# A change to a kernel

A Trainium2 kernel in raw Bass. Each change is traced through the code before it is run; then its result is given, and at the end why.

## The inputs

The reference program's inputs, by name, type and shape:

~~~text
x: float32 [4, 64, 128, 128]
L0_conv_fg_w1: float32 [16, 64]
L0_conv_fg_w2: float32 [64, 16]
L0_conv_q_w: float32 [64, 64]
L0_conv_q_b: float32 [64]
L0_conv_sr1_w: float32 [64, 64, 8, 8]
L0_conv_sr1_b: float32 [64]
L0_conv_ln1_g: float32 [64]
L0_conv_ln1_b: float32 [64]
L0_conv_kv1_w: float32 [64, 128]
L0_conv_kv1_b: float32 [128]
L0_conv_sr2_w: float32 [64, 64, 16, 16]
L0_conv_sr2_b: float32 [64]
L0_conv_ln2_g: float32 [64]
L0_conv_ln2_b: float32 [64]
L0_conv_kv2_w: float32 [64, 128]
L0_conv_kv2_b: float32 [128]
L0_conv_dw_w: float32 [64, 1, 3, 3]
L0_conv_proj_w: float32 [64, 64]
L0_conv_proj_b: float32 [64]
L1_conv_gn1_w: float32 [64]
L1_conv_gn1_b: float32 [64]
L1_conv_afno_w1: float32 [2, 4, 16, 16]
L1_conv_afno_b1: float32 [2, 4, 16]
L1_conv_afno_w2: float32 [2, 4, 16, 16]
L1_conv_afno_b2: float32 [2, 4, 16]
L1_conv_gn2_w: float32 [64]
L1_conv_gn2_b: float32 [64]
L1_conv_fe_w: float32 [64, 64]
L1_conv_fe_b: float32 [64]
L1_conv_g1_w: float32 [128, 64]
L1_conv_g1_b: float32 [128]
L1_conv_bn1_g: float32 [128]
L1_conv_bn1_b: float32 [128]
L1_conv_bn1_rm: float32 [128]
L1_conv_bn1_rv: float32 [128]
L1_conv_ca_w1: float32 [8, 128]
L1_conv_ca_b1: float32 [8]
L1_conv_ca_w2: float32 [128, 8]
L1_conv_ca_b2: float32 [128]
L1_conv_g2_w: float32 [64, 128]
L1_conv_g2_b: float32 [64]
L1_conv_bn2_g: float32 [64]
L1_conv_bn2_b: float32 [64]
L1_conv_bn2_rm: float32 [64]
L1_conv_bn2_rv: float32 [64]
L1_conv_g3_w: float32 [16, 64]
L1_conv_g3_b: float32 [16]
L1_conv_shared_w: float32 [2, 64, 64]
L1_conv_shared_b: float32 [2, 64]
L1_conv_expert_w: float32 [16, 64, 64]
L1_conv_expert_b: float32 [16, 64]
L2_conv_w1: float32 [64, 64, 20, 20]
L3_conv_spa_in_w: float32 [256, 64]
L3_conv_spa_conv_w: float32 [128, 1, 4]
L3_conv_spa_conv_b: float32 [128]
L3_conv_spa_xproj_w: float32 [36, 128]
L3_conv_spa_dt_w: float32 [128, 4]
L3_conv_spa_dt_b: float32 [128]
L3_conv_spa_A_log: float32 [128, 16]
L3_conv_spa_D: float32 [128]
L3_conv_spa_out_w: float32 [64, 128]
L3_conv_spe_in_w: float32 [32, 8]
L3_conv_spe_conv_w: float32 [16, 1, 4]
L3_conv_spe_conv_b: float32 [16]
L3_conv_spe_xproj_w: float32 [33, 16]
L3_conv_spe_dt_w: float32 [16, 1]
L3_conv_spe_dt_b: float32 [16]
L3_conv_spe_A_log: float32 [16, 16]
L3_conv_spe_D: float32 [16]
L3_conv_spe_out_w: float32 [8, 16]
L3_conv_spa_gn_w: float32 [64]
L3_conv_spa_gn_b: float32 [64]
L3_conv_spe_gn_w: float32 [64]
L3_conv_spe_gn_b: float32 [64]
L3_conv_att_w: float32 [2]
~~~

## The kernel

This version passes the check below. Parts that the changes do not touch are left out, as marked.

~~~python
import math
from contextlib import ExitStack
import numpy as np
import concourse.bass as bass
from concourse import mybir
F32 = mybir.dt.float32
BF16 = mybir.dt.bfloat16
ALU = mybir.AluOpType
ACT = mybir.ActivationFunctionType
AX = mybir.AxisListType
B, C, H, W = 4, 64, 128, 128
WF = W // 2 + 1
HW = H * W
# ... lines 14 to 16 left out
class Stage:
# ... lines 18 to 24 left out
        for sem in self.numbers:
# ... lines 26 to 28 left out
    def sb(self, name, shape, dt=F32):
        return self.ctx.enter_context(self.nc.sbuf_tensor(f"{self.name}_{name}", shape, dt))
    def ps(self, name, shape, dt=F32):
        return self.ctx.enter_context(self.nc.psum_tensor(f"{self.name}_{name}", shape, dt))
    def sem(self, name):
        sem = self.sems.enter_context(self.nc.semaphore(f"{self.name}_{name}"))
        self.numbers.append(sem)
        return sem
# ... lines 37 to 40 left out
def turns(eng, n):
    def run(body):
        body(0)
        if n > 1:
            with eng.Fori(1, n) as j:
                body(j)
# ... lines 47 to 83 left out
        (rows_done, rows_copied, spec_done, spec_copied, squared, summed, rooted) = (
            st.sem(n) for n in ("rows_done", "rows_copied", "spec_done", "spec_copied", "squared", "summed", "rooted"))
# ... lines 86 to 324 left out
NH, HD = 4, 16
# ... lines 326 to 330 left out
def keys_and_values(nc, xs, ident, ln, wk, bk, part_rows, wv, dwv, k_out, v_out):
    PC, NCH = 80, 4
    with Stage(nc, "kv") as st:
# ... lines 334 to 427 left out
            def link(ins):
                seen[0] += 1
                ins.then_inc(step, 1)
                dve.wait_ge(step, seen[0])
# ... lines 432 to 480 left out
        def _(act):
# ... lines 482 to 489 left out
            for n in range(4 * NH):
                act.wait_ge(k_done, n + 1)
                for m, (u, v) in enumerate(((0, NK1), (NK1, NK))):
                    nc.scalar.activation(kf[:, n, u:v], p_k[n % 2][:, u:v], ACT.Identity,
                                         bias=bks[:, m, n % NH:n % NH + 1]).then_inc(k_ready, 1)
# ... lines 495 to 498 left out
def patches_and_queries(nc, xf, w1, w2, bias, wq, bq, ident, xs, qp):
    HALF, QC, NQ, NX, NP, START = HW // 2, 512, B * HW // 1024, 8, 4, 44
# ... lines 501 to 503 left out
    with Stage(nc, "patch") as st:
        xr = st.sb("x", [128, B * HALF])
        wb = st.sb("wb", [128, 3, 32, C])
# ... lines 507 to 518 left out
        w_used, summed, copied, ready, xs_stored = (st.sem(n) for n in ("w_used", "summed", "copied", "ready", "xs_stored"))
# ... lines 520 to 633 left out
def attention(nc, x, qp, kd, vdr, ident, wp, bp, den, x1, st1):
    QC, T = 512, 4
# ... lines 636 to 639 left out
    HEAD = 2
    NV = 10
    GROUPS = (range(0, 4), range(4, 8), range(8, 10))
# ... lines 643 to 664 left out
    with Stage(nc, "attention") as st:
# ... lines 666 to 773 left out
        def _(pe):
# ... lines 775 to 806 left out
            def product(c, g):
                last = GROUPS[g][-1]
# ... lines 809 to 862 left out
        def _(act):
# ... lines 864 to 874 left out
            def copy_out(c):
# ... lines 876 to 1042 left out
def fourier_mlp(nc, low, st1, gmat, gwb, sign, w1, w2, bias, modes, gn_out):
    K2 = MD * MD
    with Stage(nc, "mlp") as st:
# ... lines 1046 to 1091 left out
        def _(dve):
            seen = [0]
            def link(ins):
                seen[0] += 1
                ins.then_inc(step, 1)
                dve.wait_ge(step, seen[0])
# ... lines 1098 to 1100 left out
            for b in range(B):
                last = nc.vector.bn_aggr(mv[:, b, :], stt[:, b].rearrange("p m s -> p (m s)"))
# ... lines 1103 to 1120 left out
            for b in range(B):
                last = nc.vector.tensor_scalar(xs[:, b, :], xs[:, b, :], ab[:, 0, b:b + 1], None, ALU.mult)
# ... lines 1123 to 1146 left out
        def _(act):
# ... lines 1148 to 1155 left out
            for j in range(NCK // 2):
                for s in range(2):
                    act.wait_ge(o_done[s], j + 1)
                    dst = os[:, j, :, 16 * s:16 * s + 16].rearrange("p k m -> p m k")
                    nc.scalar.activation(dst, p_o[s][:, :].rearrange("p (m k) -> p m k", m=16), ACT.Identity,
                                         bias=bs[:, 1:2]).then_inc(o_ready[s], 1)
# ... lines 1162 to 1249 left out
def second_residual(nc, x1, y, gn1, hr, st2):
    xv = x1.rearrange("(a p) c h w -> (p c) a (h w)", a=2)
    yv = y.rearrange("(a p c) h w -> (p c) a (h w)", a=2, p=2)
    with Stage(nc, "resid") as st:
# ... lines 1254 to 1278 left out
        def _(act):
            act.wait_ge(a1_ready, 1)
            for a in range(2):
                @turns(act, NCK1 // 2)
                def _(j):
                    for s in range(2):
                        act.wait_ge(x_in[s], 16 * (a * NCK1 // 2) + 16 * j + 16)
                        act.wait_ge(added[s], a * NCK1 // 2 + j)
                        nc.scalar.activation(ts[:, s, :], xs[:, s, :], ACT.Identity, scale=a1[:, a:a + 1],
                                             bias=ab[:, 1, a:a + 1]).then_inc(scaled[s], 1)
# ... lines 1289 to 1312 left out
def features(nc, hr, st2, gmat, gwb, fe_w, fe_b, feats, mean_out):
    NF = HW // 512
    with Stage(nc, "feats") as st:
# ... lines 1316 to 1357 left out
        def _(dve):
            seen = [0]
            def link(ins):
                seen[0] += 1
                ins.then_inc(step, 1)
                dve.wait_ge(step, seen[0])
            for a in range(2):
                last = nc.vector.bn_aggr(mv[:, a, :], st2[:, a].rearrange("p m s -> p (m s)"))
# ... lines 1366 to 1418 left out
NE, TOP, NSH = 16, 4, 2
NX = NSH + TOP
def routing(nc, mean, g1w, bn1, ca1, ca1b, ca2, ca2b, g2w, bn2, g3w, g3b, before, sel_out, wts_out):
    with Stage(nc, "route") as st:
# ... lines 1423 to 1444 left out
        hot = st.sb("hot", [B, TOP, NE])
# ... lines 1446 to 1469 left out
        def _(dve):
            seen = [0]
            def link(ins):
                seen[0] += 1
                ins.then_inc(step, 1)
                dve.wait_ge(step, seen[0])
# ... lines 1476 to 1497 left out
            for k in range(TOP):
                nc.vector.tensor_scalar(hot[:, k, :], rank[:, :], float(k), None, ALU.is_equal).then_inc(hot_ready, 1)
# ... lines 1500 to 1522 left out
        def _(act):
# ... lines 1524 to 1528 left out
            nc.scalar.activation(h1[:, :], p[0][:, 0:B], ACT.Gelu, scale=s1[:, 0:1], bias=s1[:, 1:2]).then_inc(active, 1)
            act.wait_ge(product, 2)
            nc.scalar.activation(ca[:, :], p[1][0:8, 0:B], ACT.Gelu, bias=c1b[:, 0:1]).then_inc(active, 1)
            act.wait_ge(product, 3)
            nc.scalar.activation(sg[:, :], p[2][:, 0:B], ACT.Sigmoid, scale=2.0, bias=c2b[:, 0:1]).then_inc(active, 1)
            act.wait_ge(product, 4)
            nc.scalar.activation(h2[:, :], p[3][0:64, 0:B], ACT.Gelu, scale=s2[:, 0:1], bias=s2[:, 1:2]).then_inc(active, 1)
            act.wait_ge(ready, 2)
            nc.scalar.activation(ex[:, :], val[:, :], ACT.Exp, scale=0.5, bias=nb[:, 0:1]).then_inc(raised, 1)
def experts(nc, hr, feats, sel, wts, we, be, ws, bs, out1):
# ... lines 1539 to 1541 left out
    with Stage(nc, "experts") as st:
        wes = st.sb("wes", [128, C, NE])
        bes = st.sb("bes", [128, NE])
        hot = st.sb("hot", [128, 2, TOP, NE])
# ... lines 1546 to 1548 left out
        bx = st.sb("bx", [128, 2, NX])
# ... lines 1550 to 1555 left out
        summed = [st.sem(f"summed{k}") for k in range(NX)]
# ... lines 1557 to 1564 left out
        def _(sp):
            for dst, src in ((wes[:, :, :], we), (bes[:, :], be)):
                sp.dma_start(dst, src).then_inc(loaded, 16)
            for a in range(2):
                sp.dma_start(wx[:, a, 0:NSH, :], ws).then_inc(loaded, 16)
                sp.dma_start(bx[:, a, 0:NSH], bs).then_inc(loaded, 16)
# ... lines 1571 to 1579 left out
            def store(a, j, s):
                sp.wait_ge(summed[NX - 1], a * N * 2 + 2 * j + s + 1)
# ... lines 1582 to 1598 left out
        def _(act):
            act.wait_ge(w_ready, 1)
            for a in range(2):
                @turns(act, N)
                def _(j):
                    for s in range(2):
                        n = a * N * 2 + 2 * j + s
                        for k in range(NX):
                            act.wait_ge(x_done, n * NX + k + 1)
                            nc.scalar.activation(p_x[k][:, :], p_x[k][:, :], ACT.Gelu, bias=bx[:, a, k:k + 1]).then_inc(x_ready, 1)
        @block.tensor
        def _(pe):
            pe.wait_ge(w_ready, 1)
            for a in range(2):
                @turns(pe, N)
                def _(j):
                    for s in range(2):
                        n = a * N * 2 + 2 * j + s
                        pe.wait_ge(f_in[s], 16 * (a * N + j) + 16)
                        for k in range(NX):
                            pe.wait_ge(summed[k], n)
# ... lines 1620 to 1622 left out
        def _(dve):
            seen = [0]
            def link(ins):
                seen[0] += 1
                ins.then_inc(step, 1)
                dve.wait_ge(step, seen[0])
            dve.wait_ge(loaded, 16 * 14)
            dve.wait_ge(zeroed, 2)
            for a in range(2):
                for k in range(TOP):
                    link(nc.vector.tensor_tensor(pk[:, :, :], wes[:, :, :], hot[:, a, k, :].unsqueeze(1).broadcast_to([128, C, NE]), ALU.mult))
                    for q in range(2):
                        r = slice(64 * q, 64 * q + 64)
                        last = nc.vector.tensor_reduce(wx[r, a, NSH + k, 64 * q:64 * q + 64], pk[r], AX.X, ALU.add)
# ... lines 1637 to 1640 left out
            for a in range(2):
                last = nc.vector.tensor_reduce(bx[:, a, NSH:NX], pb[:, a], AX.X, ALU.add)
                if a == 0:
                    link(last)
            last.then_inc(w_ready, 1)
            for a in range(2):
                @turns(dve, N)
                def _(j):
                    for s in range(2):
                        n = a * N * 2 + 2 * j + s
                        dve.wait_ge(stored[s], 16 * (a * N + j))
                        for k in range(NX):
                            dve.wait_ge(x_ready, n * NX + k + 1)
                            if k:
                                dve.wait_ge(summed[k - 1], n + 1)
                            part = os[:, s, :] if k else hr[:, a, bass.ds((2 * j + s) * 512, 512)]
                            nc.vector.scalar_tensor_tensor(os[:, s, :], p_x[k][:, :], gx[:, a, k:k + 1], part,
                                                           ALU.mult, ALU.add).then_inc(summed[k], 1)
M2 = 20
KEPT = 69
PADX = 36
def hartley_modes(nc, low, t_re, t_im, half, wm, mixc, modes, x2):
    M3 = M2 + 1
    with Stage(nc, "modes2") as st:
# ... lines 1665 to 1714 left out
            def link(ins):
                seen[0] += 1
                ins.then_inc(step, 1)
                dve.wait_ge(step, seen[0])
# ... lines 1719 to 1761 left out
        def _(act):
            @turns(act, M2 // 2)
            def _(j):
                for s in range(2):
                    act.wait_ge(o_done[s], j + 1)
                    nc.scalar.activation(o[:, :, :, bass.ds(2 * j + s, 1)].rearrange("p b k m -> p b (k m)"),
                                         p_o[s][:, 0:M2 * B].rearrange("p (k b) -> p b k", b=B), ACT.Copy).then_inc(o_copied[s], 1)
LX = B * H * KEPT
FULL = KEPT - 4
ST = 16
TK, CG, DE = 8, 8, 16
TD = TK * DE
def after(eng, sem, n):
    if not (isinstance(n, int) and n <= 0):
        eng.wait_ge(sem, n)
RA = 7
NA = RA * KEPT
NF = RA * FULL
NCA = -(-B * H // RA)
LXP = NCA * NA
JUMP = 36
SHIFT = KEPT - JUMP - 1
STEADY = W // 2 - 4
def stream(eng, n, unroll, head, tail, *parts):
    def fixed(i):
        for lag, part in parts:
            c = i - lag
            if 0 <= c < n:
                part(c, c % unroll, c // unroll)
    for i in range(head):
        fixed(i)
    with eng.Fori(0, (n - head) // unroll - 1) as j:
        for s in range(unroll):
            for lag, part in parts:
                c = head + s - lag
                part(j * unroll + c, c % unroll, j + c // unroll)
    for i in range(n - unroll, n + tail):
        fixed(i)
def spatial_mamba(nc, x2, w_in, w_conv, w_z, conv_b, w_xd, w_dt, dt_b, w_brep, w_crep, w_b, a_log, a_log2, skip_d, w_out, one_hot, fold, ident,
                  steady, ys, xf2):
    NC, UA, HEAD, NBL, NP = NCA, 4, 10, 16, 8
    OWN = 3
    FED = [j for j in range(NP) if j != OWN]
    ND = len(FED)
    with Stage(nc, "spa") as st:
# ... lines 1807 to 1812 left out
        wd = st.sb("wd", [128, 128])
        db = st.sb("db", [128, 2])
        wbr = st.sb("wbr", [128, 128])
        wcr = st.sb("wcr", [128, 128])
        wb = st.sb("wb", [128, ST])
        av = st.sb("av", [128, ST])
        av2 = st.sb("av2", [128, NBL])
# ... lines 1820 to 1822 left out
        hot = st.sb("hot", [128, 4, 128])
        fd = st.sb("fd", [128, 4, 32])
        idt = st.sb("idt", [128, 128])
        c0 = st.sb("c0", [128, 8])
        xrep = st.sb("xrep", [128, 128])
        a0 = st.sb("a0", [128, ST])
        b0 = st.sb("b0", [128, ST])
        jump = st.sb("jump", [128, ST])
        jump2 = st.sb("jump2", [128, NBL])
        xt = st.sb("xt", [128, UA, NA + 4])
        fold60 = st.sb("fold60", [128, RA])
        sg = st.sb("sg", [128, 2, NA])
        xz = st.sb("xz", [128, UA, 2, NA])
        soft = st.sb("soft", [128, NA])
        relu = st.sb("relu", [128, NA])
# ... lines 1838 to 1845 stand in the diff
        uc = st.sb("uc", [128, 2, NA])
        y2 = st.sb("y2", [128, NA])
# ... lines 1848 to 1854 stand in the diff
        (loaded, step, setup_act, setup_pe, w_ready, zeroed, jump_ready, jump_out, jump_in) = (
            st.sem(n) for n in ("loaded", "step", "setup_act", "setup_pe", "w_ready", "zeroed", "jump_ready", "jump_out", "jump_in"))
        (dt_done, x_done, z_done, b_done, c_done, x_read, z_read, soft_step, soft_ready, b_copied, c_copied) = (
            st.sem(n) for n in ("dt_done", "x_done", "z_done", "b_done", "c_done", "x_read", "z_read", "soft_step", "soft_ready",
# ... lines 1859 to 1866 stand in the diff
        def rows(t):
            return t.rearrange("p (r w) -> p r w", w=KEPT)
        def full(t):
            return rows(t)[:, :, 0:FULL]
        def jumps(t):
# ... lines 1872 to 1877 stand in the diff
        def _(sp):
            def load(c, s):
                for q in range(2):
                    sp.dma_start(xt[q * C:(q + 1) * C, s, 0:NA + 3], x2[:, bass.ds(c * NA + (PADX - SHIFT - 3 - q), NA + 3)]).then_inc(x_in[s], 16)
            def next_load(c, s, r):
                if isinstance(c, int) and c + UA >= NC:
                    return
                sp.wait_ge(z_done, c + 1)
                load(c + UA, s)
            def spread_own(c, s, r):
                sp.wait_ge(u_ready, c + 1)
                for e in range(2):
                    i = 32 * (2 * (OWN % 2) + e) + 8 * (OWN // 2)
                    sp.dma_start(uc[:, e, :], du[i:i + 8, s % 2, 1, :].unsqueeze(1).broadcast_to([8, ST, NA])).then_inc(u_in, 16)
            def store(c, s, r):
                sp.wait_ge(out_copied, c + 1)
# ... lines 1894 to 1897 left out
            for dst, src in ((wi[:, :, :], w_in), (wc[:, :, :], w_conv), (wz[:, :], w_z), (cb[:, 0:1], conv_b), (wxd[:, :], w_xd),
                             (wdt[:, :], w_dt), (db[:, 0:1], dt_b), (wbr[:, :], w_brep), (wcr[:, :], w_crep), (wb[:, :], w_b), (av[:, :], a_log),
                             (av2[:, :], a_log2), (dd[:, :], skip_d), (wo[:, :], w_out), (hot[:, :, :], one_hot), (fd[:, :, :], fold),
                             (idt[:, :], ident)):
                sp.dma_start(dst, src).then_inc(loaded, 16)
            for s in range(UA):
                load(s, s)
            sp.wait_ge(jump_ready, 1)
            sp.dma_start(steady.rearrange("(d s) -> d s", s=ST), jump[:, :]).then_inc(jump_out, 16)
# ... lines 1907 to 1910 left out
            stream(sp, NC, UA, HEAD, 4, (0, keep_x), (0, next_load), (1, spread_own), (3, store))
            for s in range(2):
                sp.wait_ge(stored[s], 16 * (NC // 2))
            for s in range(UA):
                sp.wait_ge(x_kept[s], 16 * ((NC + UA - 1 - s) // UA))
        @block.gpsimd
        def _(pool):
            nc.gpsimd.memset(fold60[:, :], float(STEADY)).then_inc(zeroed, 1)
            pool.wait_ge(zeroed, 1)
            nc.gpsimd.memset(hs[:, :, 0:SHIFT], 0.0).then_inc(zeroed, 1)
# ... lines 1921 to 1924 left out
            def step_sizes(c, s, r):
                pool.wait_ge(soft_ready, c + 1)
                after(pool, dt_spread, (c - 1) * NP)
                after(pool, u_spread, (c - 1) * ND)
                after(pool, u_in, (c - 1) * 32)
                d, e = du[:, s % 2, 0, :], du[:, s % 2, 1, :]
                nc.gpsimd.tensor_tensor(d, soft[:, :], relu[:, :], ALU.add).then_inc(dt_step, 1)
                pool.wait_ge(dt_step, 2 * c + 1)
                pool.wait_ge(activated, c + 1)
                after(pool, bx_pool, c)
                nc.gpsimd.tensor_tensor(e, d, xz[:, s, 0, :], ALU.mult).then_inc(u_ready, 1)
                pool.wait_ge(u_ready, c + 1)
                nc.gpsimd.tensor_tensor(jumps(d), jumps(d), fold60[:, :], ALU.mult).then_inc(dt_step, 1)
            def weigh(j0, j1):
                def run(c, s, r):
# ... lines 1940 to 1964 stand in the diff
                after(pe, soft_step, 3 * c - 1)
                nc.tensor.matmul(p_x[:, 0:NA], wi[:, 0, :], xt[:, s, 3:3 + NA], start=True, stop=False)
                nc.tensor.matmul(p_x[:, 0:NA], wi[:, 1, :], xt[:, s, 1:1 + NA], start=False, stop=True).then_inc(x_done, 1)
            def project_z(c, s, r):
                pe.wait_ge(x_kept[s], 16 * r + 16)
                pe.wait_ge(x_read, 2 * c + 2)
                nc.tensor.matmul(p_x[:, 0:NA], wz[:, :], xt[0:C, s, 3:3 + NA], start=True, stop=True).then_inc(z_done, 1)
            def derive_dt(c, s, r):
                pe.wait_ge(activated, c + 1)
                after(pe, c_copied, c)
                nc.tensor.matmul(p_x[:, 0:NA], wd[:, :], xz[:, s, 0, :], start=True, stop=True).then_inc(dt_done, 1)
            def derive_b(c, s, r):
                if isinstance(c, int):
                    pe.wait_ge(z_read, 2 * min(c + 2, NC))
                else:
                    pe.wait_ge(z_read, 2 * c + 4)
                pe.wait_ge(soft_step, 3 * c + 2)
                nc.tensor.matmul(p_x[:, 0:NA], wbr[:, :], xz[:, s, 0, :], start=True, stop=True).then_inc(b_done, 1)
            def derive_c(c, s, r):
                pe.wait_ge(b_copied, c + 1)
                nc.tensor.matmul(p_x[:, 0:NA], wcr[:, :], xz[:, s, 0, :], start=True, stop=True).then_inc(c_done, 1)
# ... lines 1986 to 1996 stand in the diff
                def run(c, s, r):
                    pe.wait_ge(u_ready, c + 1)
                    after(pe, bx_ready, c * ND + FED.index(j))
                    for e in range(2):
                        g = 2 * (j % 2) + e
                        v = slice(32 * g, 32 * g + 32)
                        mm = nc.tensor.matmul(p_u[:, e, 0:NA], hot[v, j // 2, :], du[v, s % 2, 1, :], start=True, stop=True)
                    mm.then_inc(u_spread, 1)
                return run
            def skip(c, s, r):
                after(pe, out_copied, c)
                nc.tensor.matmul(p_y[:, 0:NA], dg[:, :], xz[:, s, 0, :], start=True, stop=False)
            def total(q):
                def run(c, s, r):
                    pe.wait_ge(weighted, c * NP + (2 * q + 2))
                    for g in range(4):
                        mm = nc.tensor.matmul(p_y[32 * g:32 * g + 32, 0:NA], fd[:, q, :], hc[:, (4 * q + g) % 8, :], start=False, stop=(q == 3))
                    mm.then_inc(summed, 1)
                return run
            def project_out(c, s, r):
                pe.wait_ge(y_ready, c + 1)
                nc.tensor.matmul(p_y[0:C, 0:NA], wo[:, :], y2[:, :], start=True, stop=True).then_inc(out_done, 1)
            stream(pe, NC, UA, HEAD, 4,
# ... lines 2020 to 2028 left out
        def _(act):
# ... lines 2030 to 2032 left out
            def link(ins):
                seen[0] += 1
                ins.then_inc(setup_act, 1)
                act.wait_ge(setup_act, seen[0])
            link(nc.scalar.activation(av[:, :], av[:, :], ACT.Exp))
            act.wait_ge(step, 1)
            link(nc.scalar.activation(c0[:, 2:3], cb[:, 1:2], ACT.Exp))
# ... lines 2040 to 2047 stand in the diff
            link(nc.scalar.activation(a0[:, :], av[:, :], ACT.Exp, scale=c0[:, 6:7]))
            link(nc.scalar.activation(av2[:, :], av2[:, :], ACT.Exp))
            act.wait_ge(w_ready, 1)
            def read_x(c, s, r):
                act.wait_ge(x_done, c + 1)
                after(act, activated, c)
                after(act, y_ready, c - UA + 1)
                after(act, summed, 4 * (c - UA + 1))
                nc.scalar.activation(xz[:, s, 0, :], p_x[:, 0:NA], ACT.Identity, bias=cb[:, 0:1]).then_inc(x_read, 1)
                nc.scalar.activation(sg[:, 0, :], p_x[:, 0:NA], ACT.Exp, scale=-1.0, bias=cb[:, 1:2]).then_inc(x_read, 1)
            def read_z(c, s, r):
                act.wait_ge(z_done, c + 1)
                nc.scalar.activation(xz[:, s, 1, :], p_x[:, 0:NA], ACT.Copy).then_inc(z_read, 1)
                nc.scalar.activation(sg[:, 1, :], p_x[:, 0:NA], ACT.Exp, scale=-1.0).then_inc(z_read, 1)
            def sigmoid_ln(c, s, r):
                act.wait_ge(x_read, 2 * c + 2)
                act.wait_ge(z_read, 2 * c + 2)
                nc.scalar.activation(sg[:, :, :], sg[:, :, :], ACT.Ln, bias=1.0).then_inc(sig_step, 1)
            def sigmoid_exp(c, s, r):
                act.wait_ge(sig_step, c + 1)
                nc.scalar.activation(sg[:, :, :], sg[:, :, :], ACT.Exp, scale=-1.0).then_inc(sig_ready, 1)
            def softplus_in(c, s, r):
                act.wait_ge(dt_done, c + 1)
                after(act, dt_step, 2 * c - 1)
                nc.scalar.activation(soft[:, :], p_x[:, 0:NA], ACT.Abs, bias=db[:, 0:1]).then_inc(soft_step, 1)
                nc.scalar.activation(relu[:, :], p_x[:, 0:NA], ACT.Relu, bias=db[:, 0:1]).then_inc(soft_step, 1)
            def softplus_out(c, s, r):
                act.wait_ge(soft_step, 3 * c + 2)
                nc.scalar.activation(soft[:, :], soft[:, :], ACT.Exp, scale=-1.0).then_inc(soft_step, 1)
                act.wait_ge(soft_step, 3 * c + 3)
                nc.scalar.activation(soft[:, :], soft[:, :], ACT.Ln, bias=1.0).then_inc(soft_ready, 1)
            def copy_b(c, s, r):
                act.wait_ge(b_done, c + 1)
                after(act, bx_ready, ND * (c - 1))
                after(act, bx_pool, c - 1)
                nc.scalar.activation(br[:, s % 2, :], p_x[:, 0:NA], ACT.Copy).then_inc(b_copied, 1)
            def copy_c(c, s, r):
                act.wait_ge(c_done, c + 1)
                after(act, weighted, NP * (c - 1))
                nc.scalar.activation(cr2[:, s % 2, :], p_x[:, 0:NA], ACT.Copy).then_inc(c_copied, 1)
            def decay(j0, j1):
# ... lines 2089 to 2095 stand in the diff
                if isinstance(c, int):
                    after(act, stored[s % 2], 16 * (c // 2))
# ... lines 2098 to 2105 stand in the diff
            seen = [0]
            def link(ins):
                seen[0] += 1
                ins.then_inc(step, 1)
                dve.wait_ge(step, seen[0])
            dve.wait_ge(loaded, LOADS)
            link(nc.vector.tensor_scalar(cb[:, 1:2], cb[:, 0:1], -1.0, None, ALU.mult))
            dve.wait_ge(setup_act, 4)
            link(nc.vector.tensor_tensor(c0[:, 0:2], cb[:, 0:1].broadcast_to([128, 2]), c0[:, 2:3].broadcast_to([128, 2]), ALU.mult))
            link(nc.vector.tensor_copy(xrep[:, :], c0[:, 0:1].broadcast_to([128, 128])))
            dve.wait_ge(setup_pe, 1)
            link(nc.vector.tensor_copy(wd[:, :], p_d[0][:, 0:128]))
            link(nc.vector.tensor_scalar(av[:, :], av[:, :], -1.0, None, ALU.mult))
            dve.wait_ge(setup_act, 7)
# ... lines 2120 to 2126 stand in the diff
                e = slice(a * ST // 2, (a + 1) * ST // 2)
                wide = [128, ST // 2, STEADY]
                link(nc.vector.tensor_copy(a60[:, a], a0[:, e].unsqueeze(2).broadcast_to(wide)))
                link(nc.vector.tensor_copy(b60[:, a], b0[:, e].unsqueeze(2).broadcast_to(wide)))
                link(nc.vector.memset(a60[:, a, :, 0:1], 0.0))
                link(nc.vector.tensor_tensor_scan(b60[:, a].rearrange("p s n -> p (s n)"), a60[:, a].rearrange("p s n -> p (s n)"),
                                                  b60[:, a].rearrange("p s n -> p (s n)"), 0.0, ALU.mult, ALU.add))
                link(nc.vector.tensor_copy(jump[:, e], b60[:, a, :, STEADY - 1]))
            dve.sem_inc(jump_ready, 1)
# ... lines 2136 to 2167 stand in the diff
                after(dve, out_done, c)
                nc.vector.tensor_tensor(y2[:, :], p_y[:, 0:NA], xz[:, s, 1, :], ALU.mult).then_inc(y_ready, 1)
            order = []
            for j in range(NP):
                if j + 1 == NP:
                    order.append((1, feed(0)))
                elif j + 1 != OWN:
# ... lines 2175 to 2178 left out
            stream(dve, NC, UA, HEAD, 4, *order)
GP, SUB = 512, 128
NSUB = GP // SUB
LF = B * H * FULL
def spectral_mamba(nc, x2, w_in, w_conv, w_xd, w_dt, w_bc, dt_b, skip_d, a_wide, a_mask, w_out, ident, ye):
    NC, UE, HEAD = LF // GP, 4, 9
    HALF = DE // 2 * ST * TK
    DV = DE - 2
    with Stage(nc, "spe") as st:
# ... lines 2188 to 2193 left out
        db = st.sb("db", [TD, 1])
# ... lines 2195 to 2208 left out
        bx = st.sb("bx", [128, 2, DE, ST, TK])
        hs = st.sb("hs", [128, 2, DE, ST, TK])
        hc = st.sb("hc", [128, NSUB, ST, DE, TK])
        y2 = st.sb("y2", [TD, GP])
        res = st.sb("res", [C, 2, GP])
        p_pre = st.ps("p_pre", [128, GP])
        p_y = st.ps("p_y", [128, GP])
        p_bc = [st.ps(f"p_bc{s}", [128, 512]) for s in range(2)]
        p_d = [st.ps(f"p_d{h}", [128, HALF]) for h in range(2)]
# ... lines 2218 to 2222 left out
        (bc_done, cu_copied, bx_ready, bx_pool, summed, y_ready, out_done, out_copied) = (
            st.sem(n) for n in ("bc_done", "cu_copied", "bx_ready", "bx_pool", "summed", "y_ready", "out_done", "out_copied"))
        dta_done, decayed, scanned, weighted = st.sem2("dta_done"), st.sem2("decayed"), st.sem2("scanned"), st.sem2("weighted")
        block = st.block()
        def steps(k, d):
            n = d.stop - d.start
            return bcu[:, k, 2, d.start * TK:d.stop * TK].rearrange("p (d t) -> p d t", t=TK).unsqueeze(2).broadcast_to([128, n, ST, TK])
        def rows_for(v, d):
            return v.rearrange("p (s t) -> p s t", t=TK).unsqueeze(1).broadcast_to([128, d.stop - d.start, ST, TK])
        @block.sync
        def _(sp):
            def load(c, s):
                sp.dma_start(xt[0:64, s, :], x2[:, bass.ds(c * GP, GP)]).then_inc(x_in[s], 16)
            def next_load(c, s, r):
                if isinstance(c, int) and c + UE >= NC:
# ... lines 2238 to 2240 left out
            def store(c, s, r):
                sp.wait_ge(out_copied, c + 1)
                sp.dma_start(ye[:, bass.ds(c * GP, GP)], res[:, s % 2, :]).then_inc(stored[s % 2], 16)
            for dst, src in ((wi[:, :], w_in), (wc[:, :], w_conv), (wxd[:, :], w_xd), (wdt[:, :], w_dt), (wbc[:, :], w_bc),
                             (db[:, :], dt_b), (dd[:, :], skip_d), (wa[:, :], a_wide), (am[:, :], a_mask), (wo[:, :], w_out), (idt[:, :], ident)):
# ... lines 2246 to 2249 left out
            for s in range(2):
                sp.wait_ge(stored[s], 16 * ((NC + 1 - s) // 2))
        @block.gpsimd
        def _(pool):
# ... lines 2254 to 2271 left out
            def weigh(k, h):
                def run(c, s, r):
                    pool.wait_ge(scanned[h], NSUB * c + (k + 1))
                    pool.wait_ge(cu_copied, NSUB * c + (k + 1))
                    after(pool, summed, NSUB * c + (k - 3))
                    d = slice(h * DE // 2, (h + 1) * DE // 2)
                    rows = rows_for(bcu[:, k, 1, :], d)
                    nc.gpsimd.tensor_tensor(hc[:, k, :, d, :].rearrange("p s d t -> p d s t"), hs[:, k % 2, d, :, :], rows, ALU.mult)\
                        .then_inc(weighted[h], 1)
                return run
            def feed(k):
                def run(c, s, r):
                    pool.wait_ge(cu_copied, NSUB * c + (k + 1))
                    after(pool, scanned[1], NSUB * c + (k - 1))
                    d = slice(DV, DE)
                    nc.gpsimd.tensor_tensor(bx[:, k % 2, d], steps(k, d), rows_for(bcu[:, k, 0, :], d), ALU.mult).then_inc(bx_pool, 1)
# ... lines 2288 to 2292 left out
        def _(pe):
# ... lines 2294 to 2304 left out
            def project_out(c, s, r):
                pe.wait_ge(y_ready, c + 1)
                pe.wait_ge(z_read, 2 * min(c + 4, NC) if isinstance(c, int) else 2 * c + 8)
                after(pe, out_copied, c)
                nc.tensor.matmul(p_pre[0:C, :], wo[:, :], y2[:, :], start=True, stop=True).then_inc(out_done, 1)
# ... lines 2310 to 2314 left out
            def b_c_u(k):
                def run(c, s, r):
                    pe.wait_ge(u_ready, c + 1)
                    after(pe, bx_ready, NSUB * c + (k - 1))
                    after(pe, cu_copied, NSUB * c + (k - 1))
                    px = slice(SUB * k, SUB * k + SUB)
                    nc.tensor.matmul(p_bc[k % 2][:, 0:2 * TD], xz[:, s, 0, px], wbc[:, :], start=True, stop=True)
                    nc.tensor.matmul(p_bc[k % 2][:, 2 * TD:3 * TD], u[:, s % 2, px], idt[:, :], start=True, stop=True).then_inc(bc_done, 1)
                return run
            def dt_a(k, h):
                def run(c, s, r):
                    pe.wait_ge(dt_ready, c + 1)
                    after(pe, scanned[h], NSUB * c + k)
                    for q in range(2):
                        e = slice(32 * (2 * h + q), 32 * (2 * h + q) + 32)
                        mm = nc.tensor.matmul(p_d[h][:, 512 * q:512 * q + 512], dt[e, s % 2, SUB * k:SUB * k + SUB], wa[e, :], start=True, stop=True)
                    mm.then_inc(dta_done[h], 1)
# ... lines 2332 to 2336 left out
            def total(k):
                def run(c, s, r):
                    for h in range(2):
                        pe.wait_ge(weighted[h], NSUB * c + (k + 1))
                    px = slice(SUB * k, SUB * k + SUB)
                    for n in range(ST):
                        mm = nc.tensor.matmul(p_y[:, px], hc[:, k, n].rearrange("p d t -> p (d t)"), idt[:, :], start=False, stop=(k == NSUB - 1 and n == ST - 1))
                    mm.then_inc(summed, 1)
# ... lines 2345 to 2351 left out
        def _(act):
            act.wait_ge(loaded, 16 * 11)
            act.preload_act_table_set("natural_log_exp_and_others")
            nc.scalar.activation(wa[:, :], wa[:, :], ACT.Exp).then_inc(wa_exp, 1)
            act.wait_ge(w_ready, 4)
            def read_x(c, s, r):
# ... lines 2358 to 2360 left out
                nc.scalar.activation(xz[:, s, 0, :], p_pre[:, :], ACT.Copy).then_inc(x_read, 1)
                nc.scalar.activation(sg[:, 0, :], p_pre[:, :], ACT.Exp, scale=-1.0).then_inc(x_read, 1)
            def sigmoid_x(c, s, r):
                act.wait_ge(x_read, 2 * c + 2)
                nc.scalar.activation(sg[:, 0, :], sg[:, 0, :], ACT.Ln, bias=1.0).then_inc(x_step, 1)
                act.wait_ge(x_step, c + 1)
                nc.scalar.activation(sg[:, 0, :], sg[:, 0, :], ACT.Exp, scale=-1.0).then_inc(x_sig, 1)
            def read_z(c, s, r):
                act.wait_ge(z_done, c + 1)
                after(act, z_active, c)
                nc.scalar.activation(xz[:, s, 1, :], p_pre[:, :], ACT.Copy).then_inc(z_read, 1)
                nc.scalar.activation(sg[:, 1, :], p_pre[:, :], ACT.Exp, scale=-1.0).then_inc(z_read, 1)
            def sigmoid_z(c, s, r):
                act.wait_ge(z_read, 2 * c + 2)
                nc.scalar.activation(sg[:, 1, :], sg[:, 1, :], ACT.Ln, bias=1.0).then_inc(z_step, 1)
                act.wait_ge(z_step, c + 1)
                nc.scalar.activation(sg[:, 1, :], sg[:, 1, :], ACT.Exp, scale=-1.0).then_inc(z_sig, 1)
            def softplus(c, s, r):
                act.wait_ge(dt_done, c + 1)
                after(act, dt_ready, c)
                nc.scalar.activation(soft[:, :], p_pre[:, :], ACT.Abs, bias=db[:, 0:1]).then_inc(soft_step, 1)
                nc.scalar.activation(relu[:, :], p_pre[:, :], ACT.Relu, bias=db[:, 0:1]).then_inc(soft_step, 1)
                act.wait_ge(soft_step, 3 * c + 2)
                nc.scalar.activation(soft[:, :], soft[:, :], ACT.Exp, scale=-1.0).then_inc(soft_step, 1)
                act.wait_ge(soft_step, 3 * c + 3)
                nc.scalar.activation(soft[:, :], soft[:, :], ACT.Ln, bias=1.0).then_inc(soft_ready, 1)
            def copy_c_u(k):
                def run(c, s, r):
                    act.wait_ge(bc_done, NSUB * c + (k + 1))
                    after(act, bx_ready, NSUB * c + (k - 3))
                    after(act, bx_pool, NSUB * c + (k - 3))
                    after(act, weighted[0], NSUB * c + (k - 3))
                    after(act, weighted[1], NSUB * c + (k - 3))
                    nc.scalar.activation(bcu[:, k].rearrange("p q n -> p (q n)"), p_bc[k % 2][:, 0:3 * TD], ACT.Copy).then_inc(cu_copied, 1)
                return run
            def decay(k, h):
                def run(c, s, r):
                    act.wait_ge(dta_done[h], NSUB * c + (k + 1))
                    v = p_d[h][:, :].rearrange("p (n t) -> p n t", t=TK)[:, :, 1:]
                    nc.scalar.activation(v, v, ACT.Exp).then_inc(decayed[h], 1)
                return run
            def copy_out(c, s, r):
                act.wait_ge(out_done, c + 1)
# ... lines 2404 to 2407 left out
                nc.scalar.activation(res[:, s % 2, :], p_pre[0:C, :], ACT.Copy).then_inc(out_copied, 1)
# ... lines 2409 to 2414 left out
        def _(dve):
# ... lines 2416 to 2423 left out
            def feed(k):
                def run(c, s, r):
                    dve.wait_ge(cu_copied, NSUB * c + (k + 1))
                    after(dve, scanned[0], NSUB * c + (k - 1))
                    after(dve, scanned[1], NSUB * c + (k - 1))
                    d = slice(0, DV)
                    nc.vector.tensor_tensor(bx[:, k % 2, d], steps(k, d), rows_for(p_bc[k % 2][:, 0:TD], d), ALU.mult).then_inc(bx_ready, 1)
                return run
            def scan(k, h):
                def run(c, s, r):
                    dve.wait_ge(decayed[h], NSUB * c + (k + 1))
                    dve.wait_ge(bx_ready, NSUB * c + (k + 1))
                    if h == 1:
                        dve.wait_ge(bx_pool, NSUB * c + (k + 1))
                    after(dve, weighted[h], NSUB * c + (k - 1))
                    d = slice(h * DE // 2, (h + 1) * DE // 2)
                    nc.vector.tensor_tensor_scan(hs[:, k % 2, d].rearrange("p d s t -> p (d s t)"), p_d[h][:, :],
                                                 bx[:, k % 2, d].rearrange("p d s t -> p (d s t)"), 0.0, ALU.mult, ALU.add).then_inc(scanned[h], 1)
                return run
            def gate(c, s, r):
                dve.wait_ge(summed, NSUB * c + NSUB)
                dve.wait_ge(z_active, c + 1)
                after(dve, out_done, c)
                nc.vector.tensor_tensor(y2[:, :], p_y[:, :], xz[:, s, 1, :], ALU.mult).then_inc(y_ready, 1)
# ... lines 2448 to 2452 left out
def merge_branches(nc, ys, ye, x2, gmat, gwb, att, out):
# ... lines 2454 to 2457 left out
    with Stage(nc, "merge") as st:
# ... lines 2459 to 2509 left out
        def _(act):
            act.wait_ge(max_ready, 1)
            nc.scalar.activation(at[:, 3:5], at[:, 0:2], ACT.Exp, bias=at[:, 2:3]).then_inc(raised, 1)
# ... lines 2513 to 2517 left out
            for a in range(2):
                @turns(act, NS)
                def _(j):
                    for s in range(2):
                        act.wait_ge(merged[s], a * NS + j)
                        for q, t in enumerate((t1, t2)):
                            nc.scalar.activation(t[:, s, :], v[q][:, a, bass.ds((2 * j + s) * N, N)], ACT.Silu,
                                                 scale=sh[:, 0, q, a:a + 1], bias=sh[:, 1, q, a:a + 1]).then_inc(silu_ready[s], 1)
                        act.wait_ge(stored[s], 16 * (a * NS) + 16 * j)
                        nc.scalar.activation(os[:, s, :, L:W - LR], zv[:, a:a + 1].unsqueeze(2).broadcast_to([128, NR, W - LR - L]),
                                             ACT.Copy).then_inc(filled[s], 1)
# ... lines 2529 to 2534 left out
        def _(dve):
            seen = [0]
            def link(ins):
                seen[0] += 1
                ins.then_inc(step, 1)
                dve.wait_ge(step, seen[0])
# ... lines 2541 to 2556 left out
            for i in range(4):
                last = nc.vector.bn_aggr(mv[:, i, :], bs[:, i].rearrange("p m s -> p (m s)"))
# ... lines 2559 to 2720 left out
def shape_constants():
# ... lines 2722 to 2747 left out
    both = np.concatenate([rs.T, cs.T], 0) * keep
    k["c_m2"] = of_two_images(np.concatenate([both[:, :37], both[:, 96:]], 1))
    hot = np.zeros((4, 4, 8, 4, 8, ST))
# ... lines 2751 to 2765 left out
    k["before"] = np.tile(np.tril(np.ones((NE, NE)), -1), (B, 1, 1))
# ... lines 2767 to 2783 left out
def build(nc, t, out):
# ... lines 2785 to 2798 left out
    with nc.sbuf_tensor("hr", [128, 2, HW], F32) as hr:
        with nc.sbuf_tensor("st2", [128, 2, 32, 6], F32) as st2:
# ... lines 2801 to 2823 left out
~~~

## The check

Each version is built for the chip and then run in the instruction-level simulator with its race detector on. The run must end, and the outputs must be finite and agree with the reference within bounds. A version can fail by a data race, a semaphore race, a deadlock, NaN or inf, wrong values, a read of memory that it has not written, or a refusal by the build. The simulator fills memory that was never written with NaN and refuses most reads of bytes that still belong to an earlier tile.

## Change 1, to the kernel above

~~~diff
--- before.py
+++ after.py
@@ -1838,8 +1838,8 @@
         du = st.sb("du", [128, 2, 2, NA])
         br = st.sb("br", [128, 2, NA])
         cr2 = st.sb("cr2", [128, 2, NA])
-        bx = st.sb("bx", [128, NBL, NA])
-        hs = st.sb("hs", [128, NBL, NA])
+        bx = st.sb("bx", [128, NBL, NA + 1])
+        hs = st.sb("hs", [128, NBL, NA + 1])
         hc = st.sb("hc", [128, 8, NA])
         a60 = hc[:, 0:2, 0:ST // 2 * STEADY].rearrange("p a (s n) -> p a s n", n=STEADY)
         b60 = hc[:, 2:4, 0:ST // 2 * STEADY].rearrange("p a (s n) -> p a s n", n=STEADY)
@@ -1848,7 +1848,7 @@
         res = st.sb("res", [C, 2, NA])
         p_x = st.ps("p_x", [128, 512])
         p_y = st.ps("p_y", [128, 512])
-        p_d = [st.ps(f"p_d{i}", [128, 512]) for i in range(4)]
+        p_d = [st.ps(f"p_d{i}", [128, 1024]) for i in range(2)]
         p_u = st.ps("p_u", [128, 2, 512])
         x_in, stored = [st.sem(f"x_in{s}") for s in range(UA)], st.sem2("stored")
         x_kept = [st.sem(f"x_kept{s}") for s in range(UA)]
@@ -1859,8 +1859,8 @@
                                 "b_copied", "c_copied"))
         (sig_step, sig_ready, activated, dt_step, u_ready, u_in, bx_pool) = (
             st.sem(n) for n in ("sig_step", "sig_ready", "activated", "dt_step", "u_ready", "u_in", "bx_pool"))
-        (dt_spread, u_spread, decay_ready, bx_ready, scanned, weighted, summed, y_ready, out_done, out_copied) = (
-            st.sem(n) for n in ("dt_spread", "u_spread", "decay_ready", "bx_ready", "scanned", "weighted", "summed", "y_ready",
+        (dt_spread, u_spread, decay_ready, bx_ready, scanned, carried, weighted, summed, y_ready, out_done, out_copied) = (
+            st.sem(n) for n in ("dt_spread", "u_spread", "decay_ready", "bx_ready", "scanned", "carried", "weighted", "summed", "y_ready",
                                 "out_done", "out_copied"))
         LOADS = 16 * 17
         block = st.block()
@@ -1872,6 +1872,11 @@
             return rows(t)[:, :, KEPT - 1]
         def kept(t):
             return t.rearrange("p k (r w) -> p k r w", w=KEPT)[:, :, :, 0:KEPT - 1]
+        def block_of(j, e):
+            o = 512 if e else 511 - NA
+            return p_d[j % 2][:, o:o + NA]
+        def joined(t, j):
+            return t[:, 2 * j:2 * j + 2, :].rearrange("p e n -> p (e n)")[:, 0:2 * NA + 1]
         def b_kept(s):
             return rows(br[:, s % 2, :])[:, :, 0:KEPT - 1].unsqueeze(1).broadcast_to([128, 2, RA, KEPT - 1])
         @block.sync
@@ -1940,25 +1945,25 @@
                     if j0 == 0:
                         pool.wait_ge(c_copied, c + 1)
                     for j in range(j0, j1):
-                        pool.wait_ge(scanned, c * NBL + (2 * j + 2))
+                        pool.wait_ge(scanned, c * NP + (j + 1))
                         after(pool, summed, c * 4 + (j // 2 - 1))
                         k = 2 * j
-                        nc.gpsimd.tensor_tensor(hc[:, k % 8:k % 8 + 2, :], hs[:, k:k + 2, :],
+                        nc.gpsimd.tensor_tensor(hc[:, k % 8:k % 8 + 2, :], hs[:, k:k + 2, 0:NA],
                                                 cr2[:, s % 2, :].unsqueeze(1).broadcast_to([128, 2, NA]), ALU.mult).then_inc(weighted, 1)
                 return run
             def own_feed(c, s, r):
                 pool.wait_ge(b_copied, c + 1)
                 pool.wait_ge(u_in, 32 * c + 32)
-                after(pool, scanned, (c - 1) * NBL + (2 * OWN + 2))
-                nc.gpsimd.tensor_tensor(kept(bx[:, 2 * OWN:2 * OWN + 2, :]), b_kept(s), kept(uc[:, :, :]), ALU.mult).then_inc(bx_pool, 1)
+                after(pool, scanned, (c - 1) * NP + (OWN + 1))
+                nc.gpsimd.tensor_tensor(kept(bx[:, 2 * OWN:2 * OWN + 2, 0:NA]), b_kept(s), kept(uc[:, :, :]), ALU.mult).then_inc(bx_pool, 1)
             stream(pool, NC, UA, HEAD, 2, (2, own_feed), (2, weigh(0, 1)), (1, step_sizes), (2, weigh(1, 6)), (0, silu), (2, weigh(6, 8)))
         @block.tensor
         def _(pe):
             pe.wait_ge(loaded, LOADS)
             nc.tensor.matmul(p_d[0][:, 0:128], wxd[:, :], wdt[:, :], start=True, stop=True).then_inc(setup_pe, 1)
             pe.wait_ge(step, 4)
-            nc.tensor.matmul(p_d[1][:, 0:2], wd[:, :], c0[:, 0:2], start=True, stop=True).then_inc(setup_pe, 1)
-            nc.tensor.matmul(p_d[2][:, 0:ST], xrep[:, :], wb[:, :], start=True, stop=True).then_inc(setup_pe, 1)
+            nc.tensor.matmul(p_d[0][:, 512:514], wd[:, :], c0[:, 0:2], start=True, stop=True).then_inc(setup_pe, 1)
+            nc.tensor.matmul(p_d[1][:, 0:ST], xrep[:, :], wb[:, :], start=True, stop=True).then_inc(setup_pe, 1)
             pe.wait_ge(w_ready, 1)
             def project_x(c, s, r):
                 pe.wait_ge(x_in[s], 32 * r + 32)
@@ -1986,11 +1991,11 @@
             def spread_dt(j):
                 def run(c, s, r):
                     pe.wait_ge(dt_step, 2 * c + 2)
-                    after(pe, scanned, c * NBL + (2 * j - 2))
+                    after(pe, scanned, c * NP + (j - 1))
                     for e in range(2):
                         g = 2 * (j % 2) + e
                         v = slice(32 * g, 32 * g + 32)
-                        mm = nc.tensor.matmul(p_d[(2 * j + e) % 4][:, 0:NA], hot[v, j // 2, :], du[v, s % 2, 0, :], start=True, stop=True)
+                        mm = nc.tensor.matmul(block_of(j, e), hot[v, j // 2, :], du[v, s % 2, 0, :], start=True, stop=True)
                     mm.then_inc(dt_spread, 1)
                 return run
             def spread_u(j):
@@ -2040,8 +2045,8 @@
             link(nc.scalar.activation(c0[:, 2:3], c0[:, 2:3], ACT.Ln, bias=1.0))
             link(nc.scalar.activation(c0[:, 2:3], c0[:, 2:3], ACT.Exp, scale=-1.0))
             act.wait_ge(setup_pe, 2)
-            nc.scalar.activation(c0[:, 4:5], p_d[1][:, 0:1], ACT.Relu, bias=db[:, 0:1])
-            link(nc.scalar.activation(c0[:, 5:6], p_d[1][:, 0:1], ACT.Abs, bias=db[:, 0:1]))
+            nc.scalar.activation(c0[:, 4:5], p_d[0][:, 512:513], ACT.Relu, bias=db[:, 0:1])
+            link(nc.scalar.activation(c0[:, 5:6], p_d[0][:, 512:513], ACT.Abs, bias=db[:, 0:1]))
             link(nc.scalar.activation(c0[:, 5:6], c0[:, 5:6], ACT.Exp, scale=-1.0))
             link(nc.scalar.activation(c0[:, 5:6], c0[:, 5:6], ACT.Ln, bias=1.0))
             act.wait_ge(step, 6)
@@ -2089,7 +2094,7 @@
                 def run(c, s, r):
                     for k in range(2 * j0, 2 * j1):
                         act.wait_ge(dt_spread, c * NP + (k // 2 + 1))
-                        nc.scalar.activation(p_d[k % 4][:, 0:NA], p_d[k % 4][:, 0:NA], ACT.Exp, scale=av2[:, k:k + 1]).then_inc(decay_ready, 1)
+                        nc.scalar.activation(block_of(k // 2, k % 2), block_of(k // 2, k % 2), ACT.Exp, scale=av2[:, k:k + 1]).then_inc(decay_ready, 1)
                 return run
             def copy_out(c, s, r):
                 act.wait_ge(out_done, c + 1)
@@ -2098,8 +2103,14 @@
                 else:
                     act.wait_ge(stored[s % 2], 32 * r + 16 * (s // 2))
                 nc.scalar.activation(res[:, s % 2, :], p_y[0:C, 0:NA], ACT.Copy).then_inc(out_copied, 1)
-            stream(act, NC, UA, HEAD, 4, (2, decay(0, 1)), (1, softplus_in), (2, decay(1, 2)), (1, softplus_out), (2, decay(2, 3)), (0, read_x),
-                   (2, decay(3, 4)), (3, copy_out), (0, read_z), (2, decay(4, 5)), (0, sigmoid_ln), (2, decay(5, 6)), (1, copy_b),
+            def carry(h):
+                def run(c, s, r):
+                    act.wait_ge(scanned, c * NP + 4 * (h + 1))
+                    k = 8 * h
+                    nc.scalar.activation(bx[:, k:k + 8:2, NA:NA + 1], hs[:, k + 1:k + 8:2, NA - 1:NA], ACT.Copy).then_inc(carried, 1)
+                return run
+            stream(act, NC, UA, HEAD, 4, (2, decay(0, 1)), (1, softplus_in), (2, decay(1, 2)), (3, carry(1)), (1, softplus_out), (2, decay(2, 3)), (0, read_x),
+                   (2, decay(3, 4)), (3, copy_out), (0, read_z), (2, decay(4, 5)), (0, sigmoid_ln), (2, decay(5, 6)), (2, carry(0)), (1, copy_b),
                    (0, sigmoid_exp), (2, decay(6, 7)), (1, copy_c), (2, decay(7, 8)))
         @block.vector
         def _(dve):
@@ -2120,7 +2131,7 @@
             link(nc.vector.tensor_tensor(c0[:, 6:7], c0[:, 4:5], c0[:, 5:6], ALU.add))
             link(nc.vector.tensor_tensor(c0[:, 7:8], c0[:, 6:7], c0[:, 0:1], ALU.mult))
             dve.wait_ge(setup_pe, 3)
-            link(nc.vector.tensor_scalar(b0[:, :], p_d[2][:, 0:ST], c0[:, 7:8], None, ALU.mult))
+            link(nc.vector.tensor_scalar(b0[:, :], p_d[1][:, 0:ST], c0[:, 7:8], None, ALU.mult))
             dve.wait_ge(setup_act, 9)
             link(nc.vector.tensor_scalar(av2[:, :], av2[:, :], -1.0, None, ALU.mult))
             for a in range(2):
@@ -2136,32 +2147,38 @@
             link(nc.vector.tensor_tensor(wi[:, :, :], wi[:, :, :], wc[:, :, :], ALU.mult))
             link(nc.vector.tensor_scalar(dg[:, :], idt[:, :], dd[:, 0:1], None, ALU.mult))
             dve.wait_ge(jump_in, 64)
-            nc.vector.tensor_copy(bx[:, :, :].rearrange("p k (r w) -> p k r w", w=KEPT)[:, :, :, KEPT - 1],
+            nc.vector.tensor_copy(bx[:, :, 0:NA].rearrange("p k (r w) -> p k r w", w=KEPT)[:, :, :, KEPT - 1],
                                   jump2[:, :].unsqueeze(2).broadcast_to([128, NBL, RA])).then_inc(w_ready, 1)
             dve.wait_ge(w_ready, 1)
             dve.wait_ge(zeroed, 2)
+            for i in range(2):
+                link(nc.vector.memset(p_d[i][:, 511:512], 0.0))
             def feed(j):
                 def run(c, s, r):
                     if j == 0:
                         dve.wait_ge(b_copied, c + 1)
                     dve.wait_ge(u_spread, c * ND + (FED.index(j) + 1))
-                    after(dve, scanned, (c - 1) * NBL + (2 * j + 2))
-                    nc.vector.tensor_tensor(kept(bx[:, 2 * j:2 * j + 2, :]), b_kept(s), kept(p_u[:, :, 0:NA]), ALU.mult).then_inc(bx_ready, 1)
+                    after(dve, scanned, (c - 1) * NP + (j + 1))
+                    nc.vector.tensor_tensor(kept(bx[:, 2 * j:2 * j + 2, 0:NA]), b_kept(s), kept(p_u[:, :, 0:NA]), ALU.mult).then_inc(bx_ready, 1)
                 return run
             def scan(j):
                 def run(c, s, r):
-                    for k in (2 * j, 2 * j + 1):
-                        dve.wait_ge(decay_ready, c * NBL + (k + 1))
-                        if k % 2 == 0:
-                            if j == OWN:
-                                dve.wait_ge(bx_pool, c + 1)
-                            else:
-                                dve.wait_ge(bx_ready, c * ND + (FED.index(j) + 1))
-                            after(dve, weighted, (c - 1) * NP + (j + 1))
-                        start = isinstance(c, int) and c == 0
-                        v = slice(SHIFT if start else 0, NA)
-                        nc.vector.tensor_tensor_scan(hs[:, k, v], p_d[k % 4][:, v], bx[:, k, v], 0.0 if start else hs[:, k, NA - 1:NA],
-                                                     ALU.mult, ALU.add).then_inc(scanned, 1)
+                    k = 2 * j
+                    dve.wait_ge(decay_ready, c * NBL + (k + 2))
+                    if j == OWN:
+                        dve.wait_ge(bx_pool, c + 1)
+                    else:
+                        dve.wait_ge(bx_ready, c * ND + (FED.index(j) + 1))
+                    after(dve, weighted, (c - 1) * NP + (j + 1))
+                    if isinstance(c, int) and c == 0:
+                        for e in range(2):
+                            last = nc.vector.tensor_tensor_scan(hs[:, k + e, SHIFT:NA], block_of(j, e)[:, SHIFT:NA], bx[:, k + e, SHIFT:NA],
+                                                                0.0, ALU.mult, ALU.add)
+                    else:
+                        dve.wait_ge(carried, 2 * c + (j // 4 - 1))
+                        last = nc.vector.tensor_tensor_scan(joined(hs, j), p_d[j % 2][:, 511 - NA:512 + NA], joined(bx, j), hs[:, k, NA - 1:NA],
+                                                            ALU.mult, ALU.add)
+                    last.then_inc(scanned, 1)
                 return run
             def gate(c, s, r):
                 dve.wait_ge(summed, 4 * c + 4)
~~~

### Trace

1. Hunks in order.
- `bx`, `hs` widen from `NA` = 7·69 = 483 to 484 columns per block.
- `p_d` goes from four tiles of 512 to two tiles of 1024 fp32.
- New semaphore `carried`.
- New views `block_of` and `joined`.
- `weigh`, `own_feed`: `scanned` counts move from `NBL` = 16 to `NP` = 8 per chunk; slices become `0:NA`.
- Setup matmuls and their readers move to `p_d[0][:, 512:514]` and `p_d[1][:, 0:ST]`.
- `spread_dt` and `decay` use `block_of`; the wait becomes `c * NP + (j - 1)`.
- New ScalarE part `carry(h)` writes `bx` column 483 of even blocks; it is placed in the ScalarE stream.
- VectorE: the `jump2` copy is sliced; column 511 of each `p_d[i]` is zeroed; `feed` is recounted; `scan` joins two blocks for c > 0.

2. Space and shapes. PSUM: `p_x` 1 bank, `p_y` 1, `p_d` 2·2, `p_u` 2, total 8 as before. SBUF grows 2·16·4 = 128 bytes per partition. `block_of(j, 0)` is columns 28..510, inside the first bank; `block_of(j, 1)` is 512..994, inside the second. Each matmul output fits one bank. The joined scan reads `p_d` columns 28..994, 967 elements, and `joined` gives 2·483+1 = 967. The Trainium skill, "Advanced Engine Details and Errata", states that trn2 lets one instruction read several PSUM banks. The scan has one PSUM tensor input, and `carry` is a plain SBUF copy with 4 elements on each side.

3. Arithmetic of the joined scan. Position 483 takes decay from column 511 and input from `bx[:, k, 483]`. With decay 0 the state becomes that input. `carry(h)` fills `bx` blocks 8h, 8h+2, 8h+4, 8h+6 from `hs` blocks 8h+1, 8h+3, 8h+5, 8h+7 at column 482, the last state of the odd block. Positions 484..966 are block k+1, columns 0..482. This reproduces the old initial value `hs[:, k, NA - 1:NA]` for the odd block. Column 511 is written only by the memset; `start=True` clears bits, not data, and `decay` touches 28..510 and 512..994 only.

4. First reads. `bx[:, even, 483]` is first read at c = 1 after `carried >= 2 + j // 4 - 1`: 1 for j < 4, 2 for j ≥ 4. Increments come in the order `carry(0)` chunk 0, `carry(1)` chunk 0, `carry(0)` chunk 1, so `carry(h)` of chunk c is number 2c+h+1. The scan of chunk c needs 2(c−1)+h+1 = 2c+h−1, which matches the wait. Column 483 of odd blocks is never read, and `weigh` reads only `0:NA`.

5. Recounted `scanned`. Scan (c, j) now yields 8c+j+1. `weigh` waits 8c+j+1. `own_feed` waits 8(c−1)+4, scan (c−1, 3). `feed(j)` waits for scan (c−1, j). `spread_dt(j)` waits 8c+j−1, scan (c, j−2), the last reader of `p_d[j % 2]`; at j = 0 that is 8c−1, scan (c−1, 6), and at j = 1 it is 8c, scan (c−1, 7). All agree. For c = 0 two scans run and only the second increments; the PSUM page states that the VectorE queue is strict FIFO, and the two scans touch disjoint blocks.

6. Does `carry` race with the scans? `carry(h)` of chunk c waits `scanned >= 8c + 4(h+1)`, which covers the scans of chunk c that read the `bx` slots it overwrites and write the `hs` columns it reads. Scan (c+1, j) overwrites `hs[:, k+1, 482]` only after `carried` shows that copy complete. Both directions close on those two waits.

7. Deadlock? With NC = ⌈512/7⌉ = 74, at stream index i ScalarE runs `carry(1)` for chunk i−3 after `decay(1, 2)` of chunk i−2. It needs scan (i−3, 7), whose decays were issued at index i−1. `carry(0)` of chunk i−2 follows `decay(5, 6)`, and needs scan (i−2, 3), already implied by `spread_dt(5)`. Scan (c, 4) needs `carry(1)` of chunk c−1, issued at index c+2 before `decay(4, 5)`. Scan (c, 0) needs `carry(0)` of c−1 from index c+1. The tail of 4 covers lag 3, so chunk 73 runs at index 76. The TensorE stream order and part of the VectorE order are left out (2020–2028, 2175–2178). No printed wait forms a cycle.

8. Setup moves. `p_d[0][:, 0:128]` (first bank) is read by VectorE as step 4. The matmul into `512:514` follows `pe.wait_ge(step, 4)` and uses the second bank, which ScalarE reads after `setup_pe >= 2`. The third matmul goes to the first bank of `p_d[1]`, read after `setup_pe >= 3`. No two engines share a bank here.

9. The new memsets: are they ordered against TensorE? They are VectorE writes into column 511, in the first bank of each `p_d[i]`, issued after `dve.wait_ge(w_ready, 1)` and `dve.wait_ge(zeroed, 2)`. TensorE is released by the same `w_ready`, which is incremented before the memsets, and ScalarE likewise. The first `spread_dt(0)` at c = 0 writes columns 28..510 of that same bank. Its `scanned` wait is −1 and skipped by `after`; for j = 1 it is 0 and also skipped. What remains is `pe.wait_ge(dt_step, 2)`.

10. Does `dt_step >= 2` come after the memsets? `step_sizes` on GpSimd increments it after `soft_ready >= 1` and `activated >= 1`. `soft_ready` comes from ScalarE after `dt_done`, from `derive_dt` after `activated >= 1`. `activated` presumably belongs to `silu`, which is listed in the GpSimd stream, `(0, silu)`, and defined in the left-out lines 1921–1924. Further back are `read_x`, `project_x` and the loads. The printed VectorE stream parts increment `bx_ready`, `scanned` and `y_ready`, and at c = 0 every wait on these along the chain is skipped. `link` increments `step`, but TensorE waits only for `step >= 4` and ScalarE for `step >= 1` and `step >= 6`, all met during setup. No printed wait places `spread_dt(0)` or `decay(0, 1)` after the memsets.

11. Is this a fault when the columns differ? The Trainium skill, "PSUM — Partial Sum Buffer", says that two engines on one bank and quadrant collide even at disjoint columns, and that guards go by bank. The memset covers all 128 partitions of that bank, as does the matmul output. In time the memsets finish long before, since a whole projection chain precedes the matmul, but that is timing and not an ordering by semaphore. Against the later scans the memsets are closed by `link`.

12. Weighing. Counts, values, first reads and PSUM space close. One gap stays: the VectorE memset of `p_d[0][:, 511:512]` and the TensorE write of `block_of(0, 0)` share a bank with no printed ordering. The missing order holds on every schedule, though an actual overlap is unlikely, so the result depends on the detector judging by bank and by semaphore order. The forecast is a data race, a PSUM bank conflict at chunk 0, with a pass as the next most likely result.

Verdict before the run: it fails with a data race (chance of passing: 40 in 100).

### Result

The version failed with a data race.

~~~text
PsumBankConflict: PSUM bank conflict (core 0): PE WRITE(spa_p_d0) and the earlier DVE WRITE(spa_p_d0) both use PSUM bank 2, partitions 0-31, and nothing orders them: the earlier instruction is DVE instruction #2834 and engine PE is only synchronized with DVE instructions through #2833.
Prior Instruction I-29004 : DVE Memset wait:S[spa_zeroed]>=2 out=[dt.float32@spa_p_d0_set+511:[[1024, 128], [1, 1]]] mode=Const constant=0  update:S[spa_step]++1
Current Instruction I-25552 :  PE Matmult wait:S[spa_dt_step]>=2 out=[dt.float32@spa_p_d0_set+28:[[1024, 128], [1, 483]]] in=[dt.float32@spa_du_set:[[1932, 32], [1, 483]], dt.float32@spa_hot_set:[[512, 32], [1, 128]]] start_tensor_calc=True stop_tensor_calc=True tile_size=(32, 128) tile_position=(0, 0) 
~~~

## Trying a fix

Steps 9 to 11 found this fault: DVE memset #2834 on `spa_p_d0` column 511 follows the `w_ready` increment, so PE, synchronized only through #2833, may write bank 2 unordered. The `p_d[1]` memset also follows the `w_ready` increment. Both memsets must complete before the copy that increments `w_ready`.

~~~diff
--- before.py
+++ after.py
@@ -2147,4 +2147,6 @@
             link(nc.vector.tensor_tensor(wi[:, :, :], wi[:, :, :], wc[:, :, :], ALU.mult))
             link(nc.vector.tensor_scalar(dg[:, :], idt[:, :], dd[:, 0:1], None, ALU.mult))
+            for i in range(2):
+                link(nc.vector.memset(p_d[i][:, 511:512], 0.0))
             dve.wait_ge(jump_in, 64)
             nc.vector.tensor_copy(bx[:, :, 0:NA].rearrange("p k (r w) -> p k r w", w=KEPT)[:, :, :, KEPT - 1],
@@ -2152,6 +2154,4 @@
             dve.wait_ge(w_ready, 1)
             dve.wait_ge(zeroed, 2)
-            for i in range(2):
-                link(nc.vector.memset(p_d[i][:, 511:512], 0.0))
             def feed(j):
                 def run(c, s, r):
~~~

`link` makes VectorE wait for each memset before the copy that increments `w_ready`, which releases TensorE and ScalarE. The setup matmuls are covered by the earlier `setup_pe >= 3`, and no `link` call order or PSUM total changes for earlier waits. The remaining risk is a second fault hidden so far, above all in the new `carry` waits or the left-out stream orders; the printed counts close, so a pass is likely. Chance of passing: 84 in 100.

The patched version passed the check.

The pass confirms that, in the check, completing both memsets before `w_ready` supplies the missing order; the patched version was not run on a chip. The patch cures the fault and keeps the whole change, giving up only the freedom to raise `w_ready` before the memsets. The memsets need not come before the copy: raising `w_ready` from the last memset, with the copy and the first memset linked before it, should also serve (not run). The message names only `p_d[0]`, and no run tested the `p_d[1]` memset alone. The TensorE order is left out, and the wait on `bx_ready` in `spread_u(1)` might already come before `spread_dt(1)`, so the need to move that memset is not proven.

## Why change 1 failed

The rule comes from the message and agrees with the Trainium skill, "PSUM — Partial Sum Buffer": two engines on one bank and quadrant need ordering even at disjoint columns. Before the change, VectorE's printed setup accesses to `p_d` were reads finished before `w_ready`, so that one signal was enough.

On a chip an overlap would raise the collision error and likely drop the zero, but a whole projection chain precedes the matmul, so overlap looks unlikely (not run).

The trace in hindsight. Step 9 decided it, seeing that `w_ready` rises before the memsets and that the `scanned` waits of −1 and 0 are skipped; step 11 supplied the bank rule. Step 10 guessed ("presumably") at `silu` and `activated` in left-out lines; the message shows that neither they nor the left-out TensorE order add a later VectorE edge before this first matmul. Step 12's doubt is settled: the detector judges by bank and by semaphore order. Step 8's last sentence is too wide: TensorE writes those banks and VectorE or ScalarE then reads them, in the order that `setup_pe` gives. Step 7 rested partly on left-out stream orders; the patched version keeps them and ran to the end in the simulator. The trace named no second fault, and the run of the patched version showed none.

To carry over. When one engine's access to PSUM is added or moved, check that semaphores order it with every other engine's access to the same bank and quadrant, whatever the columns. For a write in setup, the increment that releases the other engines (here `w_ready`) can give that order if the write completes before it; a later wait ahead of their first access can give it too. First-trip waits that `after` skips at counts of 0 or below give no order.
